# Two-layer masked attention with null key and position bias, plus experts

A Trainium2 kernel in raw Bass, and a series of changes to it. Each change is traced through the code, then its result is given.

For each of eight steps (two layers times four batches) the kernel normalizes a batch, projects queries, keys and values, and forms scores, a softmax with a null key and the output projection; an expert stage follows. A single list, `ORDER`, fixes the sequence of work items, and each engine walks it and issues only the kinds it has a branch for. The tensor engine fills PSUM banks in two-bank rings, and the scalar and vector engines empty them into SBUF, splitting values into high and low F32R parts so that three matmuls stand for one F32 product. Order between engines comes from counted semaphores: a `Ring` counts fills in one semaphore and frees in one per bank, and plain counters such as `kv_high`, `kv_low`, `masked` and `v_done` cover SBUF buffers. `Waits` leaves out a wait whose value that engine has already awaited.

## The inputs

The reference program's inputs, by name, type and shape:

~~~text
x: float32 [4, 256, 128]
fside_16xSxS_0: float32 [16, 256, 256]
cond_64: float32 [4, 64]
mask_BxS_bk0: bool [4, 256]
mask_BxS_bf1: bool [4, 256]
L0_cond_g_in: float32 [128]
L0_cond_null_attn_bias: float32 [16]
L0_cond_Wq: float32 [128, 1024]
L0_cond_Wkv: float32 [128, 128]
L0_cond_Wo: float32 [1024, 128]
L0_cond_g_out: float32 [128]
L1_cond_g_norm: float32 [128]
L1_cond_Wq: float32 [128, 1024]
L1_cond_Wkv: float32 [128, 128]
L1_cond_q_scale: float32 [64]
L1_cond_k_scale: float32 [64]
L1_cond_null_attn_bias: float32 [16]
L1_cond_w0: float32 [1, 128]
L1_cond_b0: float32 [128]
L1_cond_g0: float32 [128]
L1_cond_w1: float32 [128, 128]
L1_cond_b1: float32 [128]
L1_cond_g1: float32 [128]
L1_cond_w2: float32 [128, 16]
L1_cond_b2: float32 [16]
L1_cond_Wout: float32 [1024, 128]
L1_cond_g_out: float32 [128]
L2_cond_wt: float32 [8, 128]
L2_cond_wg: float32 [8, 64]
L2_cond_w_gate: float32 [8, 128, 64]
L2_cond_w_up: float32 [8, 128, 64]
L2_cond_w_down: float32 [8, 64, 128]
L2_cond_sw_gate: float32 [128, 128]
L2_cond_sw_up: float32 [128, 128]
L2_cond_sw_down: float32 [128, 128]
L3_cond_wt: float32 [8, 128]
L3_cond_wg: float32 [8, 64]
L3_cond_w_gate: float32 [8, 128, 64]
L3_cond_w_up: float32 [8, 128, 64]
L3_cond_w_down: float32 [8, 64, 128]
L3_cond_sw_gate: float32 [128, 128]
L3_cond_sw_up: float32 [128, 128]
L3_cond_sw_down: float32 [128, 128]
~~~

## The kernel

This version passes the check below. Parts that the changes do not touch are left out, as marked.

~~~python
from contextlib import ExitStack
import numpy as np
import concourse.bass as bass
from concourse import mybir
F32 = mybir.dt.float32
F32R = mybir.dt.float32r
U8 = mybir.dt.uint8
ALU = mybir.AluOpType
ACT = mybir.ActivationFunctionType
AX = mybir.AxisListType
P = 128
B, N, D = 4, 256, 128
H, DH = 16, 64
INNER = H * DH
TILES = B * N // P
E, M, SM, G = 8, 64, 128, 64
EPS = 1e-5
FAR = 1e30
HALF_T = 512
EXPERT_TILES = E * M // P
DOWN_TILES = EXPERT_TILES + 1
CREDIT = 1
ANSWERS = 2 * B
STEPS = 16
PAIRS = H // 2
QKV = INNER + 2 * DH + H
KV = QKV - INNER
QUADS = [(0, 2 * g, 0) for g in range(4)] + [(1, 2 * g, kb) for g in range(4) for kb in range(2)]
NB_SLOTS, PROB_SLOTS, PT_SLOTS = 8, 8, 3
def layer_of(s):
    return s // B
def attention_order():
    items = []
    def put(at, kind, s, n=0):
        items.append((at, len(items), kind, s, n))
    for s in range(ANSWERS):
# ... lines 37 to 62 left out
                    put(base - 8.4 + 4.5 * t + 1.2 * c, "qt", s, 2 * t + c)
                    put(base - 8.2 + 4.5 * t + 1.2 * c, "q_hi", s, 2 * t + c)
                    put(base - 8.0 + 4.5 * t + 1.2 * c, "q_lo", s, 2 * t + c)
        for i in range(STEPS):
            put(base + i - 4.5, "cut", s, i)
            put(base + i, "S", s, i)
            put(base + i + 0.1, "min", s, i)
            put(base + i + 0.6, "exp", s, i)
        for u, (half, pair, kb) in enumerate(QUADS):
            at = base + 8 * half + pair + 1 + 2.2 + 1.0 * kb
            put(at, "T", s, u)
            put(at + 0.05, "T_hi", s, u)
            put(at + 0.3, "T_lo", s, u)
            put(at + 1.1, "V", s, u)
            if kb == half:
                put(at + 2.6, "O", s, 4 * half + pair // 2)
        for half in range(2):
            last = base + 8 * half + 7
            put(last + 1.15, "null", s, half)
            put(last + 1.7, "null_exp", s, half)
            put(last + 2.4, "null_sum", s, half)
            put(last + 3.15, "null_recip", s, half)
            put(last + 3.3, "null_share", s, half)
            put(last + 4.3, "Z", s, half)
            put(last + 4.7, "Ze", s, half)
# ... lines 88 to 95 left out
            put(proj + 3.0, "out", s, half)
    for n, at in enumerate((10, 17)):
        put(at, "h", 0, n)
        put(at + 2, "h_norm", 0, n)
        put(at + 4, "h_silu", 0, n)
# ... lines 101 to 112 left out
ORDER = attention_order()
QUADS_OF = {(half, pair + j): [u for u, (h, p, _) in enumerate(QUADS) if (h, p) == (half, pair)][-1]
            for half, pair, _ in QUADS for j in range(2)}
class Ring:
    def __init__(self, name, kinds, sem, banks):
        self.banks = banks
        self.full = sem(name + "_full")
        self.free = [sem(f"{name}_free{i}") for i in range(2)]
        self.at = {item: c for c, item in enumerate(it for it in ORDER if it[0] in kinds)}
    def bank(self, *item):
        return self.banks[self.at[item] % 2]
    def needs(self, *item):
        c = self.at[item]
        return self.free[c % 2], c // 2
    def filled(self, *item):
        return self.full, self.at[item] + 1
    def frees(self, *item):
        return self.free[self.at[item] % 2]
    def emptied(self, *item):
        c = self.at[item]
        return self.free[c % 2], c // 2 + 1
class Waits:
    def __init__(self, eng):
        self.eng, self.seen = eng, {}
    def wait_ge(self, which, value):
        if value > self.seen.get(which.name, 0):
            self.seen[which.name] = value
            self.eng.wait_ge(which, value)
class Chain:
    def __init__(self, eng, sem):
        self.eng, self.sem, self.base, self.n = eng, sem, 0, 0
    def __call__(self, instruction):
        instruction.then_inc(self.sem, 1)
        self.n += 1
        return instruction
    def settle(self):
        self.eng.wait_ge(self.sem, self.base + self.n)
    def enter(self, iteration, per_iteration):
        self.before, self.per = self.base + self.n, per_iteration
        self.base, self.n = self.before + iteration * per_iteration, 0
    def leave(self, iterations):
        assert self.n == self.per, (self.n, self.per)
        self.base, self.n = self.before + iterations * self.per, 0
def build(nc, a, out):
    with ExitStack() as ctx:
        _build(nc, ctx, a, out)
def _build(nc, ctx, a, out):
    def sb(name, shape, dt=F32):
        return ctx.enter_context(nc.sbuf_tensor("sb_" + name, shape, dt))
    def sem(name):
        return ctx.enter_context(nc.semaphore(name))
    bank = [ctx.enter_context(nc.psum_tensor(f"bank{i}", [P, 512], F32)) for i in range(8)]
# ... lines 165 to 170 left out
    with ExitStack() as first:
        bias0 = first.enter_context(nc.sbuf_tensor("sb_bias0", [P, H, P], F32))
        bias1 = first.enter_context(nc.sbuf_tensor("sb_bias1", [P, H, N], F32))
# ... lines 174 to 177 left out
    def sb(name, shape, dt=F32):
        return attention.enter_context(nc.sbuf_tensor("sb_" + name, shape, dt))
    with ExitStack() as early:
        stage = early.enter_context(nc.sbuf_tensor("sb_stage", [P, INNER + 2 * DH], F32))
        mask_u8 = early.enter_context(nc.sbuf_tensor("sb_mask_u8", [P, 2, B, N], U8))
# ... lines 183 to 209 left out
    mlp_var = sb("mlp_var", [P, 2])
    mlp_r = sb("mlp_r", [P, 2])
    xn = sb("xn", [P, 2, D])
    xnT_hi = sb("xnT_hi", [P, N], F32R)
    xnT_lo = sb("xnT_lo", [P, N], F32R)
    kv = sb("kv", [P, 2, KV])
    sq_k = sb("sq_k", [P, 2, DH])
    ss_k = sb("ss_k", [P, 2])
    rk = sb("rk", [P, 2])
    kn = sb("kn", [P, 2, DH])
    k_src = sb("k_src", [P, 2, 2, 3 * DH], F32R)
    k_bd = sb("k_bd", [P, 2, 2, 2, N], F32R)
    v_a = sb("v_a", [P, 2, 2, 2, DH], F32R)
    v_b = sb("v_b", [P, 2, 2, 2, DH], F32R)
    sq = sb("sq", [P, INNER])
    ss = sb("ss", [P, 2, H])
    rq = sb("rq", [P, 2, H])
    qn = sb("qn", [P, 2, INNER])
    qT_hi = sb("qT_hi", [P, 2, PAIRS, N], F32R)
    qT_lo = sb("qT_lo", [P, 2, PAIRS, N], F32R)
    t0 = sb("t0", [P, 2, 2, H])
    low = sb("low", [P, 2, 2, H])
    total = sb("total", [P, 2, 2, H])
    below = sb("below", [P, 2, H])
    p_null = sb("p_null", [P, 2, H])
    shares = sb("shares", [P, 2, 2, H])
    prob = sb("prob", [P, PROB_SLOTS, 2, N])
    pT_hi = sb("pT_hi", [P, PT_SLOTS, 4, P], F32R)
    pT_lo = sb("pT_lo", [P, PT_SLOTS, 4, P], F32R)
    zT = sb("zT", [2 * H, 2, P])
    oT = sb("oT", [P, 2, PAIRS, P])
    r_rows = sb("r_rows", [P, PAIRS, P])
    ln_sb = sb("ln", [P, 2, D])
    flat = qn[:].rearrange("p t d -> p (t d)")
    me = flat[:, 0:2 * D].rearrange("p (n d) -> p n d", d=D)
    mhT = flat[:, 2 * D:2 * D + N]
    mh = flat[:, 2 * D + N:4 * D + N].rearrange("p (n d) -> p n d", d=D)
    mlp_rows = flat[:, 6 * D:9 * D].rearrange("p (n d) -> p n d", d=D)
    w1 = flat[:, 9 * D:10 * D]
    pos_rows = flat[0:2, 10 * D:12 * D]
    w0b0 = flat[0:2, 12 * D:13 * D]
# ... lines 251 to 253 left out
    scratch = nc.dram_tensor("bias_table", [H, P, N + P], F32, kind="Internal").ap()
    recip_rows = nc.dram_tensor("recip_rows", [ANSWERS, 2, H, P], F32, kind="Internal").ap()
# ... lines 256 to 259 left out
    masks_made, bias_cut = sem("masks_made"), sem("bias_cut")
    w_scaled, w_high, w_low = sem("w_scaled"), sem("w_high"), sem("w_low")
    null_sum, null_rs, null_k_made, null_product, w_made = (
        sem("null_sum"), sem("null_rs"), sem("null_k_made"), sem("null_product"), sem("w_made"))
    mlp_dve, mlp_act, mlp_pool = sem("mlp_dve"), sem("mlp_act"), sem("mlp_pool")
    table_stored, toep_loaded = sem("table_stored"), sem("toep_loaded")
    var_made, rstd_made, xn_made, xn_high = sem("var_made"), sem("rstd_made"), sem("xn_made"), sem("xn_high")
    k_squared, k_summed, rk_made, kn_made = sem("k_squared"), sem("k_summed"), sem("rk_made"), sem("kn_made")
    kv_high, kv_low = sem("kv_high"), sem("kv_low")
    q_squared, q_summed, rq_made, qn_made, q_high = (
        sem("q_squared"), sem("q_summed"), sem("rq_made"), sem("qn_made"), sem("q_high"))
    nb_made, masked, probs = sem("nb_made"), sem("masked"), sem("probs")
    pT_high, v_done, o_even, o_odd = sem("pT_high"), sem("v_done"), sem("o_even"), sem("o_odd")
    below_made, p_null_made, total_made, recip_made, shares_made = (
        sem("below_made"), sem("p_null_made"), sem("total_made"), sem("recip_made"), sem("shares_made"))
    out_stats_made, out_mv_made = sem("out_stats_made"), sem("out_mv_made")
    recip_stored, recip_loaded, scaled = sem("recip_stored"), sem("recip_loaded"), sem("scaled")
    out_var_made, out_r_made, ln_made, answered = (
        sem("out_var_made"), sem("out_r_made"), sem("ln_made"), sem("answered"))
    stored = sem("stored")
    attention.close()
    moe.allocate(permanent)
    block = ctx.enter_context(nc.Block())
    def prob_of(s, i):
        half = i // PAIRS
        return prob[:, (STEPS * s + i) % PROB_SLOTS, :, 0:P * (half + 1)]
    def q_emptied(s, half, pair):
        return t_ring.emptied("qt", s, 2 * half + pair // 4) if layer_of(s) else p_ring.emptied("q", s, pair // 2)
# ... lines 288 to 326 left out
    def _(eng):
# ... lines 328 to 352 left out
        w.wait_ge(w_scaled, 1)
        act.activation(w_hi[0][:, 0:INNER + 2 * DH], stage[:], ACT.Copy).then_inc(w_high, 1)
        for kind, s, n in ORDER:
            lay, buf = layer_of(s), s % 2
            if kind == "xl":
                w.wait_ge(*t_ring.filled("xt", s, 0))
                act.activation(xnT_hi[:], t_ring.bank("xt", s, 0)[:, 0:N], ACT.Copy).then_inc(xn_high, 1)
            if kind == "kv":
                w.wait_ge(*p_ring.filled("kv", s, 0))
                act.activation(kv[:].rearrange("p t d -> p (t d)"), p_ring.bank("kv", s, 0)[:, 0:2 * KV], ACT.Copy)\
                    .then_inc(p_ring.frees("kv", s, 0), 1)
                if lay == 1:
                    w.wait_ge(*p_ring.emptied("kv", s, 0))
                    act.activation(sq_k[:], kv[:, :, 0:DH], ACT.Square).then_inc(k_squared, 1)
            if kind == "k_hi":
                w.wait_ge(*p_ring.emptied("kv", s, 0))
                act.activation(v_a[:, buf], kv[:, :, DH:2 * DH].unsqueeze(2).to_broadcast([P, 2, 2, DH]), ACT.Copy)\
                    .then_inc(kv_high, 1)
                w.wait_ge(kn_made, s + 1)
                act.activation(k_src[:, :, 0, DH:2 * DH], kn[:], ACT.Copy).then_inc(kv_high, 1)
            if kind == "ke":
                w.wait_ge(*t_ring.filled("kt", s, n))
                act.activation(k_bd[:, buf, :, :, n * P:n * P + P],
                               t_ring.bank("kt", s, n)[:].rearrange("p (a b k) -> p a b k", a=2, b=2), ACT.Copy)\
                    .then_inc(t_ring.frees("kt", s, n), 1)
            if kind == "q_square":
                w.wait_ge(*p_ring.filled("q", s, n))
# ... lines 380 to 382 left out
                act.activation(sq[:, n % 2 * 512:n % 2 * 512 + 512], p_ring.bank("q", s, n)[:], ACT.Square)\
                    .then_inc(q_squared, 1)
            if kind == "q_hi" and lay == 0:
                w.wait_ge(*p_ring.filled("q", s, n))
                act.activation(qT_hi[:, buf, 2 * n:2 * n + 2].rearrange("p j q -> p (j q)"),
                               p_ring.bank("q", s, n)[:], ACT.Copy).then_inc(q_high, 1)
            if kind == "q_hi" and lay == 1:
                w.wait_ge(*t_ring.filled("qt", s, n))
                t, c = divmod(n, 2)
                act.activation(qT_hi[:, buf, 4 * c:4 * c + 4, t * P:t * P + P],
                               t_ring.bank("qt", s, n)[:].rearrange("p (j q) -> p j q", j=4), ACT.Copy)\
                    .then_inc(q_high, 1)
            if kind == "exp":
                half, pair = divmod(n, PAIRS)
                p = prob_of(s, n)
                for j in range(2):
                    h = 2 * pair + j
                    w.wait_ge(masked, 2 * (STEPS * s + n) + j + 1)
                    act.activation(p[:, j], p[:, j], ACT.Exp, scale=-1.0, bias=low[:, buf, half, h:h + 1],
                                   accum_out=total[:, buf, half, h:h + 1]).then_inc(probs, 1)
            if kind == "T_hi":
                c = len(QUADS) * s + n
                w.wait_ge(*t_ring.filled("T", s, n))
                if c >= PT_SLOTS:
                    w.wait_ge(v_done, c - PT_SLOTS + 1)
                act.activation(pT_hi[:, c % PT_SLOTS].rearrange("p j q -> p (j q)"), t_ring.bank("T", s, n)[:],
                               ACT.Copy).then_inc(pT_high, 1)
            if kind == "O":
                half, g = divmod(n, 4)
                c = 8 * s + n
                u = g if half == 0 else 4 + 2 * g + 1
                w.wait_ge(v_done, len(QUADS) * s + u + 1)
                if s > 0:
                    w.wait_ge(*p_ring.filled("W", s - 1, half))
                src = o_bank[c % 2][0:DH].rearrange("p (j c q) -> p j c q", j=2, c=2)[:, :, 0]
                act.activation(oT[0:DH, half, 2 * g:2 * g + 2], src, ACT.Copy).then_inc(o_even, 1)
            if kind == "null_exp":
                w.wait_ge(below_made, 2 * s + n + 1)
                act.activation(p_null[:, n], below[:, n], ACT.Exp).then_inc(p_null_made, 1)
            if kind == "Ze":
                w.wait_ge(*t_ring.filled("Z", s, n))
                act.activation(zT[:, n], t_ring.bank("Z", s, n)[0:2 * H, 0:P], ACT.Copy)\
                    .then_inc(t_ring.frees("Z", s, n), 1)
            if kind == "We":
                w.wait_ge(*p_ring.filled("W", s, n))
                if s > 0:
                    w.wait_ge(answered, 2 * s - 1 + n)
                act.activation(ln_sb[:, n], p_ring.bank("W", s, n)[:, 0:D], ACT.Copy)\
                    .then_inc(p_ring.frees("W", s, n), 1)
            if kind == "NW":
                w.wait_ge(*p_ring.filled("NW", s, 0))
                act.activation(null_w[:, s], p_ring.bank("NW", s, 0)[0:H, 0:D], ACT.Copy)\
                    .then_inc(p_ring.frees("NW", s, 0), 1)
            if kind == "table_out":
                w.wait_ge(*t_ring.emptied("table", 0, 0))
                act.dma_start(scratch, table.unsqueeze(1).to_broadcast([H, P, N + P])).then_inc(table_stored, 16)
            if kind == "h_norm":
                w.wait_ge(mlp_dve, MLP_DVE_H[n])
# ... lines 441 to 443 left out
    def _(eng):
# ... lines 445 to 447 left out
        for kind, s, n in ORDER:
# ... lines 449 to 487 left out
            if kind == "scale":
                w.wait_ge(o_even, 8 * s + 4 * n + 4)
                w.wait_ge(o_odd, 8 * s + 4 * n + 4)
                w.wait_ge(recip_loaded, 32 * (2 * s + n) + 32)
                pool.tensor_tensor(oT[:, n], oT[:, n], r_rows[:], ALU.mult).then_inc(scaled, 1)
            if kind == "null":
                w.wait_ge(masked, 2 * (STEPS * s + PAIRS * n + PAIRS))
                pool.tensor_tensor(below[:, n], low[:, s % 2, n], t0[:, s % 2, n], ALU.subtract).then_inc(below_made, 1)
            if kind == "null_sum":
                w.wait_ge(p_null_made, 2 * s + n + 1)
# ... lines 498 to 508 left out
            if kind == "out":
# ... lines 510 to 512 left out
                pool.tensor_scalar(ln_sb[:, n], ln_sb[:, n], out_mv[:, n, 0:1], out_r[:, n:n + 1],
                                   ALU.subtract, ALU.mult).then_inc(pool_step, 1)
                w.wait_ge(pool_step, 2 * c + 1)
                pool.tensor_tensor(ln_sb[:, n], ln_sb[:, n], gain_out[:, lay], ALU.mult).then_inc(pool_step, 1)
# ... lines 517 to 535 left out
    def _(eng):
# ... lines 537 to 539 left out
        def weight_null(layer):
            w.wait_ge(null_product, layer + 1)
            product = (prob[:, 0:2].rearrange("p a b (h d) -> p (a b h) d", d=DH) if layer == 0 else
                       stage[:, 0:INNER].rearrange("p (h d) -> p h d", d=DH))
            chain(dve.tensor_reduce(w_null[:], product, AX.X, ALU.add))
            chain.settle()
            chain(dve.tensor_copy(w_hi[layer][:, QKV - H:], w_null[:]))
            chain.settle()
            dve.tensor_tensor(w_lo[layer][:, QKV - H:], w_null[:], w_hi[layer][:, QKV - H:].bitcast(F32), ALU.subtract)\
                .then_inc(w_made, 1)
# ... lines 550 to 553 left out
        for kind, s, n in ORDER:
# ... lines 555 to 569 left out
            if kind == "norm":
                w.wait_ge(rstd_made, s + 1)
                for t in range(2):
                    dve.tensor_scalar(xn[:, t], x_sb[:, 2 * b + t], mv[:, t, 0:1], rstd[:, t:t + 1],
                                      ALU.subtract, ALU.mult).then_inc(xn_made, 1)
            if kind == "xl":
                w.wait_ge(xn_high, s + 1)
                dve.tensor_tensor(xnT_lo[:], t_ring.bank("xt", s, 0)[:, 0:N], xnT_hi[:].bitcast(F32), ALU.subtract)\
                    .then_inc(t_ring.frees("xt", s, 0), 1)
                if s == 0:
                    w.wait_ge(w_high, 1)
                    dve.tensor_tensor(w_lo[0][:, 0:INNER + 2 * DH], stage[:],
                                      w_hi[0][:, 0:INNER + 2 * DH].bitcast(F32), ALU.subtract).then_inc(w_low, 1)
                    weight_null(0)
                    w.wait_ge(loaded["masks"], 32)
# ... lines 585 to 587 left out
            if kind == "k_norm":
                w.wait_ge(*p_ring.emptied("kv", s, 0))
                if lay == 0:
                    dve.tensor_scalar(kn[:], kv[:, :, 0:DH], -0.125, None, ALU.mult).then_inc(kn_made, 1)
                    dve.tensor_tensor(t0[:, buf], kv[:, :, 2 * DH:],
                                      null_bias[:, 0].unsqueeze(1).to_broadcast([P, 2, H]), ALU.subtract)\
                        .then_inc(dve_step, 1)
                    chain.n += 1
                else:
                    w.wait_ge(k_squared, s - B + 1)
                    chain(dve.tensor_reduce(ss_k[:], sq_k[:], AX.X, ALU.add))
                    chain.settle()
                    dve.tensor_scalar(ss_k[:], ss_k[:], 1e-24, None, ALU.max).then_inc(k_summed, 1)
            if kind == "k_hi" and lay == 1:
                w.wait_ge(rk_made, s - B + 1)
                for t in range(2):
                    ins = dve.scalar_tensor_tensor(kn[:, t], kv[:, t, 0:DH], rk[:, t:t + 1], k_gain[:],
                                                   ALU.mult, ALU.mult)
                ins.then_inc(kn_made, 1)
            if kind == "k_lo":
                w.wait_ge(kv_high, 2 * s + 2)
                dve.tensor_tensor(k_src[:, :, 1, DH:2 * DH], kn[:], k_src[:, :, 0, DH:2 * DH].bitcast(F32),
                                  ALU.subtract).then_inc(kv_low, 1)
                dve.tensor_tensor(v_b[:, buf], kv[:, :, DH:2 * DH].unsqueeze(2).to_broadcast([P, 2, 2, DH]),
                                  v_a[:, buf].bitcast(F32), ALU.subtract).then_inc(kv_low, 1)
            if kind == "q_lo" and lay == 0:
                w.wait_ge(q_high, 4 * s + n + 1)
                dve.tensor_tensor(qT_lo[:, buf, 2 * n:2 * n + 2].rearrange("p j q -> p (j q)"),
                                  p_ring.bank("q", s, n)[:],
                                  qT_hi[:, buf, 2 * n:2 * n + 2].rearrange("p j q -> p (j q)").bitcast(F32),
                                  ALU.subtract).then_inc(p_ring.frees("q", s, n), 1)
            if kind == "q_lo" and lay == 1:
                w.wait_ge(q_high, 4 * s + n + 1)
                t, c = divmod(n, 2)
                dve.tensor_tensor(qT_lo[:, buf, 4 * c:4 * c + 4, t * P:t * P + P],
                                  t_ring.bank("qt", s, n)[:].rearrange("p (j q) -> p j q", j=4),
                                  qT_hi[:, buf, 4 * c:4 * c + 4, t * P:t * P + P].bitcast(F32),
                                  ALU.subtract).then_inc(t_ring.frees("qt", s, n), 1)
            if kind == "q_sums":
                w.wait_ge(q_squared, 4 * (s - B) + 2 * n + 2)
# ... lines 628 to 630 left out
            if kind == "q_norm":
                w.wait_ge(rq_made, 2 * (s - B) + n + 1)
                for c in range(2):
                    r = rq[:, n, 8 * c:8 * c + 8].unsqueeze(2).to_broadcast([P, 8, DH])
                    dve.tensor_tensor(qn[:, n, c * 512:c * 512 + 512].rearrange("p (h d) -> p h d", d=DH),
                                      p_ring.bank("q", s, 2 * n + c)[:].rearrange("p (h d) -> p h d", d=DH), r,
                                      ALU.mult).then_inc(p_ring.frees("q", s, 2 * n + c), 1)
                chain(dve.tensor_tensor(t0[:, buf, n], kv[:, n, 2 * DH:], rq[:, n], ALU.mult))
                chain.settle()
                chain(dve.tensor_tensor(t0[:, buf, n], t0[:, buf, n], null_bias[:, 1], ALU.subtract))
            if kind == "min":
                half, pair = divmod(n, PAIRS)
# ... lines 643 to 646 left out
                    chain.settle()
                if c >= PROB_SLOTS:
                    of, i = divmod(c - PROB_SLOTS, STEPS)
                    w.wait_ge(*t_ring.filled("T", of, QUADS_OF[divmod(i, PAIRS)]))
                w.wait_ge(nb_made, c + 1)
                w.wait_ge(*s_ring.filled("S", s, n))
                for j in range(2):
                    h = 2 * pair + j
                    ins = dve.tensor_tensor_reduce(p[:, j], s_ring.bank("S", s, n)[:, j * keys:j * keys + keys],
                                                   nb[:, c % NB_SLOTS, j, 0:keys], 1.0, t0[:, buf, half, h:h + 1],
                                                   ALU.add, ALU.min, low[:, buf, half, h:h + 1])
                    ins.then_inc(masked, 1)
            if kind == "T_lo":
                c = len(QUADS) * s + n
                w.wait_ge(pT_high, c + 1)
                dve.tensor_tensor(pT_lo[:, c % PT_SLOTS].rearrange("p j q -> p (j q)"), t_ring.bank("T", s, n)[:],
                                  pT_hi[:, c % PT_SLOTS].rearrange("p j q -> p (j q)").bitcast(F32), ALU.subtract)\
                    .then_inc(t_ring.frees("T", s, n), 1)
            if kind == "O":
                half, g = divmod(n, 4)
                c = 8 * s + n
                u = g if half == 0 else 4 + 2 * g + 1
                w.wait_ge(v_done, len(QUADS) * s + u + 1)
                if s > 0:
                    w.wait_ge(*p_ring.filled("W", s - 1, half))
                src = o_bank[c % 2][DH:P].rearrange("p (j c q) -> p j c q", j=2, c=2)[:, :, 1]
                dve.tensor_copy(oT[DH:P, half, 2 * g:2 * g + 2], src).then_inc(o_odd, 1)
            if kind == "null_recip":
                w.wait_ge(total_made, 2 * s + n + 1)
                dve.reciprocal(shares[:, n, 1], total[:, buf, n]).then_inc(recip_made, 1)
            if kind == "W_stats":
                w.wait_ge(*p_ring.emptied("W", s, n))
# ... lines 679 to 682 left out
            if kind == "h":
# ... lines 684 to 687 left out
                if n == 0:
                    dve.tensor_copy(flat_h, src).then_inc(t_ring.frees("h", 0, n), 1)
                else:
                    dve.tensor_tensor(mh, src.rearrange("p (n d) -> p n d", d=D),
                                      mlp_rows[:, 2].unsqueeze(1).to_broadcast([P, 2, D]), ALU.add)\
                        .then_inc(t_ring.frees("h", 0, n), 1)
                w.wait_ge(*t_ring.emptied("h", 0, n))
                for c in range(2):
# ... lines 696 to 715 left out
            if kind == "ht":
                w.wait_ge(*t_ring.filled("ht", 0, n))
                dve.tensor_copy(mhT, t_ring.bank("ht", 0, n)[:, 0:N]).then_inc(t_ring.frees("ht", 0, n), 1)
            if kind == "table":
                dve.memset(table[:, N:], -FAR).then_inc(consts, 1)
                w.wait_ge(*t_ring.filled("table", 0, 0))
                w.wait_ge(consts, 3)
                dve.tensor_scalar(table[:, 0:N], t_ring.bank("table", 0, 0)[0:H, 0:N], b2, None, ALU.add)\
                    .then_inc(t_ring.frees("table", 0, 0), 1)
            if kind == "w1":
                body = slice(0, INNER + 2 * DH)
# ... lines 727 to 750 left out
    def _(eng):
# ... lines 752 to 754 left out
        for kind, s, n in ORDER:
# ... lines 756 to 769 left out
            if kind == "kv":
# ... lines 771 to 777 left out
                ins.then_inc(full, 1)
            if kind == "q" and lay == 0:
                w.wait_ge(*t_ring.emptied("xt", s, 0))
                w.wait_ge(w_low, 1)
                for j in range(2):
                    cols = slice((2 * n + j) * P, (2 * n + j) * P + P)
                    for i, (lhs, rhs) in enumerate(((w_hi, xnT_hi), (w_hi, xnT_lo), (w_lo, xnT_hi))):
                        ins = pe.matmul(dst[:, j * N:j * N + N], lhs[0][:, cols], rhs[:], start=(i == 0), stop=(i == 2))
                ins.then_inc(full, 1)
            if kind == "q" and lay == 1:
                t, c = divmod(n, 2)
                for i, (lhs, rhs) in enumerate(((xnT_hi, w_hi), (xnT_hi, w_lo), (xnT_lo, w_hi))):
                    ins = pe.matmul(dst[:], lhs[:, t * P:t * P + P], rhs[1][:, c * 512:c * 512 + 512],
                                    start=(i == 0), stop=(i == 2))
                ins.then_inc(full, 1)
            if kind == "qt":
                t, c = divmod(n, 2)
                w.wait_ge(*p_ring.emptied("q", s, n))
                for j in range(4):
                    ins = pe.transpose(dst[:, j * P:j * P + P], qn[:, t, (4 * c + j) * P:(4 * c + j) * P + P], ident[:])
                ins.then_inc(full, 1)
            if kind == "kt":
                w.wait_ge(kv_low, 2 * s + 2)
                for part in range(2):
                    for blk, first in enumerate((DH, 0)):
                        at = (2 * part + blk) * P
                        ins = pe.transpose(dst[:, at:at + P], k_src[:, n, part, first:first + P].bitcast(F32), ident[:])
                ins.then_inc(full, 1)
            if kind == "S":
                half, pair = divmod(n, PAIRS)
                c = STEPS * s + n
                if c >= 2:
                    w.wait_ge(masked, 2 * c - 2)
                w.wait_ge(*t_ring.emptied("kt", s, half))
                w.wait_ge(*q_emptied(s, half, pair))
                keys = P * (half + 1)
                dst = s_ring.bank("S", s, n)[:, 0:2 * keys]
                for i, (lhs, part) in enumerate(((qT_hi, 0), (qT_hi, 1), (qT_lo, 0))):
                    ins = pe.matmul(dst, lhs[:, buf, pair, half * P:half * P + P], k_bd[:, buf, part, :, 0:keys],
                                    start=(i == 0), stop=(i == 2))
                ins.then_inc(s_ring.full, 1)
            if kind == "T":
                half, pair, kb = QUADS[n]
                w.wait_ge(probs, 2 * (STEPS * s + PAIRS * half + pair + 2))
                for j in range(4):
                    p = prob_of(s, PAIRS * half + pair + j // 2)
                    ins = pe.transpose(dst[:, j * P:j * P + P], p[:, j % 2, kb * P:kb * P + P], ident[:])
                ins.then_inc(full, 1)
            if kind == "V":
                half, pair, kb = QUADS[n]
                c = len(QUADS) * s + n
                quad = 8 * s + 4 * half + pair // 2
                w.wait_ge(*t_ring.emptied("T", s, n))
                w.wait_ge(kv_low, 2 * s + 2)
                if kb == 0 and quad >= 2:
                    w.wait_ge(o_even, quad - 1)
                    w.wait_ge(o_odd, quad - 1)
                for i, (v, p) in enumerate(((v_a, pT_hi), (v_a, pT_lo), (v_b, pT_hi))):
                    ins = pe.matmul(o_bank[quad % 2][:], v[:, buf, kb].rearrange("p c d -> p (c d)"),
                                    p[:, c % PT_SLOTS].rearrange("p j q -> p (j q)"),
                                    start=(kb == 0 and i == 0), stop=(kb == half and i == 2))
                ins.then_inc(v_done, 1)
            if kind == "Z":
                w.wait_ge(shares_made, 2 * s + n + 1)
                pe.transpose(dst[0:2 * H, 0:P], shares[:, n].rearrange("p c h -> p (c h)"), ident[:]).then_inc(full, 1)
            if kind == "W":
                w.wait_ge(loaded["wo"], 16 * 3)
                w.wait_ge(scaled, 2 * s + n + 1)
                w.wait_ge(*p_ring.emptied("NW", lay, 0))
                for j in range(PAIRS):
                    pe.matmul(dst[:, 0:D], oT[:, n, j], wo[lay][:, j], start=(j == 0), stop=False)
                pe.matmul(dst[:, 0:D], zT[0:H, n], null_w[:, lay], start=False, stop=True).then_inc(full, 1)
            if kind == "NW":
# ... lines 851 to 872 left out
MLP_DVE_VAR, MLP_DVE_H, MLP_DVE_SILU = (1, 4), (2, 5), (3, 6)
class Moe:
    WEIGHT_WORDS = 2 * (2 * DOWN_TILES * P + DOWN_TILES * D + 2 * E) + B + B * P + EXPERT_TILES * P + E * E
# ... lines 876 to 913 left out
        def dma(dst, src):
            sp.dma_start(dst, src).then_inc(self.loaded, 16)
# ... lines 916 to 930 left out
    N_LOADS = 12 + 4 + 3
    def scalar(self, act):
        bank = self.bank
        for layer in range(2):
            if layer == 0:
                for c in range(2):
                    act.wait_ge(self.x_turned, c + 1)
                    act.activation(self.xT_hi[:, c * 512:c * 512 + 512], bank[c][:], ACT.Copy).then_inc(self.x_hi, 1)
            else:
                act.wait_ge(self.added, 2 + CREDIT)
                act.activation(self.xT_hi[:], self.xT[:], ACT.Copy).then_inc(self.x_hi, 2)
            if layer == 0:
                act.wait_ge(self.loaded, 16 * self.N_LOADS)
                act.activation(self.w_hi[0][:], self.w_raw[0][:], ACT.Copy).then_inc(self.w_hi_done, 1)
            act.wait_ge(self.shifted, layer + 1)
            act.activation(self.score[:], self.score[:], ACT.Exp, scale=0.5).then_inc(self.exps, 1)
            if layer == 0:
                act.activation(self.w_hi[1][:], self.w_raw[1][:], ACT.Copy).then_inc(self.w_hi_done, 1)
            with act.Fori(2 * layer, 2 * layer + 2) as v:
                for m in range(DOWN_TILES):
# ... lines 951 to 953 left out
        for c in range(2):
            act.wait_ge(self.out_turned, c + 1)
            act.activation(self.leak[:, c], bank[c][:], ACT.Copy).then_inc(self.out_ready, 1)
    def prepare(self, dve, chain):
        dve.wait_ge(self.loaded, 16 * self.N_LOADS)
        dve.tensor_copy(self.g_rep[:], self.gT[:].unsqueeze(2).to_broadcast([G, B, P])).then_inc(self.consts, 1)
        dve.tensor_copy(self.sel[:], self.sel_raw[:]).then_inc(self.consts, 1)
    def vector(self, dve, chain):
        bank, score, red = self.bank, self.score, self.red
        def over(x):
            return x.unsqueeze(2).to_broadcast([P, TILES, E])
        def weights_low(layer):
            dve.wait_ge(self.w_hi_done, layer + 1)
            dve.tensor_tensor(self.w_lo[layer][:], self.w_raw[layer][:], self.w_hi[layer][:].bitcast(F32),
                              ALU.subtract).then_inc(self.w_ready, 1)
        for layer in range(2):
            if layer == 0:
# ... lines 971 to 985 left out
            chain.settle()
            dve.tensor_tensor(score[:], lg, over(red[:]), ALU.subtract).then_inc(self.shifted, 1)
            dve.wait_ge(self.exps, layer + 1)
            chain(dve.tensor_reduce(red[:], score[:], AX.X, ALU.add))
# ... lines 990 to 1047 left out
    def gpsimd(self, pool):
        pass
# ... lines 1050 to 1077 left out
                def down(m):
                    pe.wait_ge(self.hidden, v * DOWN_TILES + m + 1 + CREDIT)
                    if m == 0:
                        pe.wait_ge(self.added, v + CREDIT)
                    return pe.matmul(bank[0][:], self.w_down[layer][:, m], self.hid[:, m], start=(m == 0),
                                     stop=(m == DOWN_TILES - 1))
# ... lines 1084 to 1102 left out
    def store(self, sp, out, stored):
        for c in range(2):
            sp.wait_ge(self.out_ready, c + 1)
            sp.dma_start(out.rearrange("(c t p) d -> c p t d", p=P, t=4)[c],
                         self.leak[:, c].rearrange("p (t d) -> p t d", d=D)).then_inc(stored, 16)
        sp.wait_ge(stored, 32)
# ... lines 1109 to 1125 left out
def kernel(**inputs):
# ... lines 1127 to 1156 left out
    aps = {n: nc.dram_tensor("in_" + n, v.shape, mybir.dt.from_np(v.dtype), kind="ExternalInput").ap()
           for n, v in arrays.items()}
    out = nc.dram_tensor("out", (B * N, D), F32, kind="ExternalOutput").ap()
# ... lines 1160 to 1163 left out
~~~

## The check

Each version is built for the chip and then run in the instruction-level simulator with its race detector on. The run must end, and the outputs must be finite and agree with the reference within bounds. A version can fail by a data race (a PSUM bank conflict among them), a semaphore race, a deadlock, NaN or inf, wrong values, a read of memory that it has not written, or a refusal by the build. The simulator fills memory that was never written with NaN and refuses most reads of bytes that still belong to an earlier tile.

## Change 1, to the kernel above

~~~diff
--- before.py
+++ after.py
@@ -72,7 +72,6 @@
             at = base + 8 * half + pair + 1 + 2.2 + 1.0 * kb
             put(at, "T", s, u)
             put(at + 0.05, "T_hi", s, u)
-            put(at + 0.3, "T_lo", s, u)
             put(at + 1.1, "V", s, u)
             if kb == half:
                 put(at + 2.6, "O", s, 4 * half + pair // 2)
@@ -219,8 +218,7 @@
     kn = sb("kn", [P, 2, DH])
     k_src = sb("k_src", [P, 2, 2, 3 * DH], F32R)
     k_bd = sb("k_bd", [P, 2, 2, 2, N], F32R)
-    v_a = sb("v_a", [P, 2, 2, 2, DH], F32R)
-    v_b = sb("v_b", [P, 2, 2, 2, DH], F32R)
+    v_a = sb("v_a", [P, 2, 2, 2, DH])
     sq = sb("sq", [P, INNER])
     ss = sb("ss", [P, 2, H])
     rq = sb("rq", [P, 2, H])
@@ -234,8 +232,7 @@
     p_null = sb("p_null", [P, 2, H])
     shares = sb("shares", [P, 2, 2, H])
     prob = sb("prob", [P, PROB_SLOTS, 2, N])
-    pT_hi = sb("pT_hi", [P, PT_SLOTS, 4, P], F32R)
-    pT_lo = sb("pT_lo", [P, PT_SLOTS, 4, P], F32R)
+    pT = sb("pT", [P, PT_SLOTS, 4, P])
     zT = sb("zT", [2 * H, 2, P])
     oT = sb("oT", [P, 2, PAIRS, P])
     r_rows = sb("r_rows", [P, PAIRS, P])
@@ -269,7 +266,7 @@
     q_squared, q_summed, rq_made, qn_made, q_high = (
         sem("q_squared"), sem("q_summed"), sem("rq_made"), sem("qn_made"), sem("q_high"))
     nb_made, masked, probs = sem("nb_made"), sem("masked"), sem("probs")
-    pT_high, v_done, o_even, o_odd = sem("pT_high"), sem("v_done"), sem("o_even"), sem("o_odd")
+    v_done, o_even, o_odd = sem("v_done"), sem("o_even"), sem("o_odd")
     below_made, p_null_made, total_made, recip_made, shares_made = (
         sem("below_made"), sem("p_null_made"), sem("total_made"), sem("recip_made"), sem("shares_made"))
     out_stats_made, out_mv_made = sem("out_stats_made"), sem("out_mv_made")
@@ -405,8 +402,8 @@
                 w.wait_ge(*t_ring.filled("T", s, n))
                 if c >= PT_SLOTS:
                     w.wait_ge(v_done, c - PT_SLOTS + 1)
-                act.activation(pT_hi[:, c % PT_SLOTS].rearrange("p j q -> p (j q)"), t_ring.bank("T", s, n)[:],
-                               ACT.Copy).then_inc(pT_high, 1)
+                act.activation(pT[:, c % PT_SLOTS].rearrange("p j q -> p (j q)"), t_ring.bank("T", s, n)[:],
+                               ACT.Copy).then_inc(t_ring.frees("T", s, n), 1)
             if kind == "O":
                 half, g = divmod(n, 4)
                 c = 8 * s + n
@@ -608,8 +605,6 @@
                 w.wait_ge(kv_high, 2 * s + 2)
                 dve.tensor_tensor(k_src[:, :, 1, DH:2 * DH], kn[:], k_src[:, :, 0, DH:2 * DH].bitcast(F32),
                                   ALU.subtract).then_inc(kv_low, 1)
-                dve.tensor_tensor(v_b[:, buf], kv[:, :, DH:2 * DH].unsqueeze(2).to_broadcast([P, 2, 2, DH]),
-                                  v_a[:, buf].bitcast(F32), ALU.subtract).then_inc(kv_low, 1)
             if kind == "q_lo" and lay == 0:
                 w.wait_ge(q_high, 4 * s + n + 1)
                 dve.tensor_tensor(qT_lo[:, buf, 2 * n:2 * n + 2].rearrange("p j q -> p (j q)"),
@@ -656,12 +651,6 @@
                                                    nb[:, c % NB_SLOTS, j, 0:keys], 1.0, t0[:, buf, half, h:h + 1],
                                                    ALU.add, ALU.min, low[:, buf, half, h:h + 1])
                     ins.then_inc(masked, 1)
-            if kind == "T_lo":
-                c = len(QUADS) * s + n
-                w.wait_ge(pT_high, c + 1)
-                dve.tensor_tensor(pT_lo[:, c % PT_SLOTS].rearrange("p j q -> p (j q)"), t_ring.bank("T", s, n)[:],
-                                  pT_hi[:, c % PT_SLOTS].rearrange("p j q -> p (j q)").bitcast(F32), ALU.subtract)\
-                    .then_inc(t_ring.frees("T", s, n), 1)
             if kind == "O":
                 half, g = divmod(n, 4)
                 c = 8 * s + n
@@ -797,7 +786,7 @@
                     ins = pe.transpose(dst[:, j * P:j * P + P], qn[:, t, (4 * c + j) * P:(4 * c + j) * P + P], ident[:])
                 ins.then_inc(full, 1)
             if kind == "kt":
-                w.wait_ge(kv_low, 2 * s + 2)
+                w.wait_ge(kv_low, s + 1)
                 for part in range(2):
                     for blk, first in enumerate((DH, 0)):
                         at = (2 * part + blk) * P
@@ -828,14 +817,12 @@
                 c = len(QUADS) * s + n
                 quad = 8 * s + 4 * half + pair // 2
                 w.wait_ge(*t_ring.emptied("T", s, n))
-                w.wait_ge(kv_low, 2 * s + 2)
+                w.wait_ge(kv_high, 2 * s + 2)
                 if kb == 0 and quad >= 2:
                     w.wait_ge(o_even, quad - 1)
                     w.wait_ge(o_odd, quad - 1)
-                for i, (v, p) in enumerate(((v_a, pT_hi), (v_a, pT_lo), (v_b, pT_hi))):
-                    ins = pe.matmul(o_bank[quad % 2][:], v[:, buf, kb].rearrange("p c d -> p (c d)"),
-                                    p[:, c % PT_SLOTS].rearrange("p j q -> p (j q)"),
-                                    start=(kb == 0 and i == 0), stop=(kb == half and i == 2))
+                ins = pe.matmul(o_bank[quad % 2][:], v_a[:, buf, kb].rearrange("p c d -> p (c d)"),
+                                pT[:, c % PT_SLOTS].rearrange("p j q -> p (j q)"), start=(kb == 0), stop=(kb == half))
                 ins.then_inc(v_done, 1)
             if kind == "Z":
                 w.wait_ge(shares_made, 2 * s + n + 1)
~~~

The change replaces the three-product high/low split of probabilities and values with one plain F32 matmul of `v_a` and `pT`, dropping `v_b`, `pT_lo`, `pT_high` and the `T_lo` step. Two things are to be checked: whether every remaining wait on `kv_low` matches one increment per step, and whether `t_ring.emptied("T", s, n)` and `kv_high` order each `V` matmul after the writes of `pT` and `v_a`.

The `k_lo` branch now carries one `.then_inc(kv_low, 1)`, on the write of `k_src[:, :, 1, DH:2 * DH]`, so step `s` brings the count to `s + 1`: 1 at step 0, 8 at step 7. The printed wait left on it is `w.wait_ge(kv_low, s + 1)` under `kt`. That write itself follows `w.wait_ge(kv_high, 2 * s + 2)`, so both parts of `k_src` are complete before the transposes.

`T_hi` writes slot `c % PT_SLOTS` of `pT` and increments `t_ring.frees("T", s, n)`: one increment per `T` item, from the only engine whose printed code now reads that item. `emptied` asks for `c // 2 + 1`, which includes that increment. The slot's former reader, `V` item `c - 3`, is covered by `v_done` at `c - 2`.

For `v_a`, `k_hi` increments `kv_high` twice per step from the scalar queue, which the Trainium skill's TensorE page calls strict FIFO, so `2 * s + 2` covers step `s`. `start=(kb == 0), stop=(kb == half)` brackets one matmul for half 0 and two for half 1, so each group accumulates completely.

Verdict: it passes the check.

Result: the version passed the check.

## Change 2, to the kernel above

~~~diff
--- before.py
+++ after.py
@@ -72,7 +72,6 @@
             at = base + 8 * half + pair + 1 + 2.2 + 1.0 * kb
             put(at, "T", s, u)
             put(at + 0.05, "T_hi", s, u)
-            put(at + 0.3, "T_lo", s, u)
             put(at + 1.1, "V", s, u)
             if kb == half:
                 put(at + 2.6, "O", s, 4 * half + pair // 2)
~~~

The change removes the `T_lo` entry from the order that `attention_order` builds and leaves the vector engine's `T_lo` branch and all waits as they were. Two things are to be checked: whether `t_ring.frees("T", s, n)` is still incremented for each wait on `t_ring.emptied("T", s, n)`, and whether `pT_lo` is written before the `V` matmul reads it.

In the printed code `.then_inc(t_ring.frees("T", s, n), 1)` stands in one branch only, the vector engine's `if kind == "T_lo":`. With no such entry in `ORDER`, that branch never issues. `V` still has `w.wait_ge(*t_ring.emptied("T", s, n))`, whose value `c // 2 + 1` includes the item's own increment. For step 0, unit 0, `put` places `T` at base + 3.2, `S` 4 at base + 4, `V` at base + 4.3 and `S` 5 at base + 5. The tensor queue issues five score blocks, then stops at this `V`.

`S` 5 sits behind it. The vector engine's `min` for `n` = 5 waits for that score block, so `masked` stays at 10, two for each of five blocks. GpSimd's `null` for half 0 needs `2 * (STEPS * s + PAIRS * n + PAIRS)`, which is 16. Later items on that bank must be filled by the tensor engine before they are freed, so no queue holds an instruction that would release it.

At the second place, `pT_lo` has no writer left in the printed code, so `V` would read a buffer that was never filled. The wait stands before those matmuls, so the deadlock is met first.

Verdict: it deadlocks.

Result: the version deadlocked.

~~~text
DeadlockException: Deadlock detected!
simulate(): machine quiescent with 60 timeline(s) still parked — deadlock:
  core 0 I-1504: parked on SemWait { wait: SyncWait { sync_type: semaphore, id: 178, ant_name: Some("masked"), wait_mode: sem_ge_imm, wait_value: Some(16), wait_reg: None }, receive_overhead_ns: 35 }
  core 0 I-1505: parked on DeviceAcquire { device: Engine { engine: Pool, component: WAIT_STAGE }, role: OTHER, parts: DeviceParts { mask: 65535, mode: 0 } }
  core 0 I-1507: parked on DeviceAcquire { device: Engine { engine: Pool, component: WAIT_STAGE }, role: OTHER, parts: DeviceParts { mask: 65535, mode: 0 } }
  core 0 I-2162: parked on SemWait { wait: SyncWait { sync_type: semaphore, id: 100, ant_name: Some("s_full"), wait_mode: sem_ge_imm, wait_value: Some(6), wait_reg: None }, receive_overhead_ns: 7 }
[cut]
~~~

## Change 3, to the kernel above

~~~diff
--- before.py
+++ after.py
@@ -797,7 +797,7 @@
                     ins = pe.transpose(dst[:, j * P:j * P + P], qn[:, t, (4 * c + j) * P:(4 * c + j) * P + P], ident[:])
                 ins.then_inc(full, 1)
             if kind == "kt":
-                w.wait_ge(kv_low, 2 * s + 2)
+                w.wait_ge(kv_low, s + 1)
                 for part in range(2):
                     for blk, first in enumerate((DH, 0)):
                         at = (2 * part + blk) * P
~~~

The change lowers the `kv_low` threshold that the tensor engine waits for before the `kt` transposes from `2 * s + 2` to `s + 1`. Two things are to be checked: whether `kv_low` at `s + 1` implies, for every `s`, that the low part of `k_src` for that `s` is written, and whether the high part written by `act.activation` is likewise ordered before the transposes.

`k_lo` increments `kv_low` twice per step: first on the write of `k_src[:, :, 1, DH:2 * DH]`, then on `v_b`. The low part of step `s` is therefore complete at count `2 * s + 1`. The new threshold `s + 1` reaches that only for `s` = 0. For `s` = 1 it is 2, which step 0 alone supplies. Step 1's full count, 4, is awaited by step 1's `V`, which follows `S` and hence `kt` on the tensor queue.

The high part is written by the scalar engine's `k_hi` after `w.wait_ge(kn_made, s + 1)`. Its printed waits on `kt` transposes are `t_ring.filled("kt", s, n)` in `ke`; before step 1's `k_hi` these cover step 0 only. Step 1's first transpose reads `k_src[:, 0, 0, DH:DH + P]`, the first half of which `k_hi` overwrites, and neither side waits for the other.

The transposes of step 1 may thus read step 0's keys while the scalar engine replaces them: a data race on `k_src`. The low write is unordered too, but it follows `kv_high` at 4, so the high write meets the race first.

Verdict: it fails with a data race.

Result: the version failed with a data race.

~~~text
RaceCondition: Single-core race (core 0)
WRITE(sb_k_src) without proper synchronization with prior op READ(sb_k_src) which is PE instruction #85, but this WRITE is only synchronized with PE instructions through #78.
Prior Instruction I-3886 :  PE Matmult out=[dt.float32@bank3_set:[[512, 128], [1, 128]]] in=[dt.float32@sb_ident_set:[[128, 128], [1, 128]], dt.float32@sb_k_src_set+64:[[768, 128], [1, 128]]] start_tensor_calc=True stop_tensor_calc=True is_transpose=True tile_size=(128, 128) tile_position=(0, 0) 
Current Instruction I-265 : ACT Activation wait:S[kn_made]>=2 out=[dt.float32r@sb_k_src_set+64:[[768, 128], [384, 2], [1, 64]]] in=[dt.float32@sb_kn_set:[[128, 128], [1, 128]], 0, 1, 0] func=ActivationFunctionType.Copy  update:S[kv_high]++1
~~~
